# Selective state-space block followed by top-one routed expert layer

A Trainium2 kernel in raw Bass, and a series of changes to it. Each change is traced through the code, then its result is given.

The kernel processes eight blocks of 512 tokens; `body(b, p)` scans block b state by state while it prepares block b + 1 and finishes block b - 1. Each engine has its own instruction stream, and counting semaphores alone order the streams. PE writes the scan inputs into the `dv` banks, uses `bank[0]` and `bank[1]` for projections and transposes, and accumulates the state products into `ysum`; ACT computes the decays, DVE runs the scans and most products, and Pool takes one state in four. Finished rows are scattered to a region per expert in `rows_d`. After the blocks in program order, tiles of 128 rows are loaded into eight `f_row` buffers, pass through the expert whose weights lie in `w_all`, and are stored to `out_d` by indirect DMA.

## The inputs

The reference program's inputs, by name, type and shape:

~~~text
L0_attn_x: float32 [8, 512, 128]
L0_attn_in_proj_w: float32 [512, 128]
L0_attn_in_proj_b: float32 [512]
L0_attn_conv_w: float32 [256, 4]
L0_attn_conv_b: float32 [256]
L0_attn_A_log: float32 [16, 256]
L0_attn_D: float32 [256]
L0_attn_x_proj_w: float32 [96, 256]
L0_attn_dt_proj_w: float32 [256, 64]
L0_attn_dt_proj_b: float32 [256]
L0_attn_out_proj_w: float32 [128, 256]
L0_attn_out_proj_b: float32 [128]
L0_ffn_W1: float32 [8, 128, 512]
L0_ffn_b1: float32 [8, 512]
L0_ffn_W2: float32 [8, 512, 128]
L0_ffn_b2: float32 [8, 128]
L0_ffn_Wr: float32 [128, 8]
L0_ffn_br: float32 [8]
~~~

## The kernel

This version passes the check below. Parts that the changes do not touch are left out, as marked.

~~~python
import numpy as np
import concourse.bass as bass
import concourse.mybir as mybir
from contextlib import ExitStack
P = 128
NB, L, DM = 8, 512, 128
TILES = L // P
H, S, R = 2, 16, 64
DI = H * P
TAPS = 4
E, FF = 8, 512
FK = FF // P
TOK = NB * L
REGION = TOK + P
FU = 8
FTILES = TOK // P + E
EARLY = 2 * FU
assert EARLY * P <= (NB - 1) * L - E * (P - 1)
ROWS = E * REGION + (FTILES - TOK // P) * P
RW = 2 * DM + 2
NO_TOKEN = TOK
RANKS = 64
BW = P + 1
EW = FF + FK * DM + FK + DM
EPS = 1e-5
QUAD_A = (1.0093575430011281, -0.08225440736378242, -1.424741164592344, -2.3216937658543895)
QUAD_B = (1.106067408717108, 3.2574833956522826, 2.702115883781287, 0.43240884150072795)
LEAD = 0.0052325939439559314
PACK = [("ident", P), ("minus_half", TILES), ("eps", TILES), ("b_in", 2 * H), ("conv_w", H * TAPS), ("conv_b", H),
# ... lines 30 to 34 left out
AT, PACK_W = {}, 0
# ... lines 36 to 38 left out
FIRST = AT["w_in"][1]
GROUPS, TERMS = S // 4, 3
POOL_STATES = tuple(4 * g + 2 for g in range(GROUPS))
VEC_STATES = tuple(s for s in range(S) if s not in POOL_STATES)
NV, NP_ = len(VEC_STATES), len(POOL_STATES)
K_SLOT = (0, 1, 2, 1)
SUMS = 2 * GROUPS * TERMS
def vec_before(s):
    return sum(1 for q in VEC_STATES if q < s)
def pool_before(s):
    return sum(1 for q in POOL_STATES if q < s)
def early(n, m=1):
    return isinstance(n, int) and n < m
SP_PADS = 5
PADS_AT = 6
def after(k, c, n=1):
    return (k, c + n) if c + n < FU else (k + 1, c + n - FU)
def ahead(k, c):
    return (k, c - 1) if c else (k - 1, FU - 1)
def starts(k, c, n):
    return isinstance(k, int) and FU * k + c < n
def ends(k, c, n=1):
    return isinstance(k, int) and FU * k + c >= FTILES - n
def program(nc, x_d, pack_d, experts_d, out_d, c_scratch, rows_d):
    F32, I32 = mybir.dt.float32, mybir.dt.int32
    ALU, ACT, AX = mybir.AluOpType, mybir.ActivationFunctionType, mybir.AxisListType
    ctx = ExitStack()
    with ctx:
        def sb(name, shape, dt=F32):
            return ctx.enter_context(nc.sbuf_tensor(name, shape, dt))
        def sem(name):
            return ctx.enter_context(nc.semaphore(name))
        pack = sb("pack", [P, PACK_W])
        def const(name):
            return pack[:, AT[name][0]:AT[name][1]]
        ident, bidiag, before, ones = const("ident"), const("bidiag"), const("before"), const("ones")
        w_in, b_in = const("w_in"), const("b_in")
        conv_w = const("conv_w").rearrange("p (h k) -> p h k", h=H)
# ... lines 77 to 107 left out
        skip = [sb(f"skip{i}", [P, H, L]) for i in range(2)]
        dt = [sb(f"dt{i}", [P, H, L]) for i in range(2)]
        big = sb("big", [P, S * TILES * BW + S * L])
        delta = big[:, 0:S * TILES * BW].rearrange("p (s j c) -> p s j c", s=S, j=TILES)
# ... lines 112 to 114 left out
        k_st = [sb(f"k_st{i}", [P, H, L]) for i in range(3)]
        prod = [sb(f"prod{i}", [P, H, L]) for i in range(4)]
        y = sb("y", [P, H, L])
        x_res = sb("x_res", [P, TILES, DM])
        row = sb("row", [P, TILES, RW])
        stat2, mv2 = sb("stat2", [P, TILES, 6]), sb("mv2", [P, TILES, 2])
        var2, rstd2 = sb("var2", [P, TILES]), sb("rstd2", [P, TILES])
        xn2T = xnT
        logit, shifted, expd = (sb(n, [P, TILES, E]) for n in ("logit", "shifted", "expd"))
        top, chosen, zsum = (sb(n, [P, TILES]) for n in ("top", "chosen", "zsum"))
        is_top, cand = (sb(n, [P, TILES, E]) for n in ("is_top", "cand"))
        one_hot = sb("one_hot", [P, TILES + 1, E])
        slot_e, slot_m, slot = sb("slot_e", [P, TILES, E]), sb("slot_m", [P, TILES, E]), sb("slot", [P, TILES])
        slot_i = sb("slot_i", [P, TILES], I32)
        filled = sb("filled", [P, E])
        token = sb("token", [P, TILES])
        def flat(v):
            return v[:, :, :].rearrange("p h t -> p (h t)")
        plan_w = [0]
        def plan(width, dt=F32):
            at = plan_w[0]
            plan_w[0] += width
            v = flat(square[0])[0:1, at:at + width]
            return v if dt == F32 else v.bitcast(dt)
        STAGE = max(EARLY, FTILES - EARLY)
        count, n_tiles, end_tile, filled_i, jump = plan(E), plan(E), plan(E), plan(E, I32), plan(E)
        taken = plan(E + 1)
        full = plan(E * (TOK // P)).rearrange("p (e j) -> p e j", e=E)
# ... lines 143 to 154 left out
        bank = [ctx.enter_context(nc.psum_tensor(f"bank{i}", [P, L], F32)) for i in range(2)]
        dv = [[ctx.enter_context(nc.psum_tensor(f"dv{h}_{i}", [P, L], F32)) for i in range(2)] for h in range(H)]
        f_turn, f_hid = [dv[h][0] for h in range(2)], [dv[h][1] for h in range(2)]
        ysum = ctx.enter_context(nc.psum_tensor("ysum", [P, H, L], F32))
# ... lines 159 to 192 left out
        def _(sp):
# ... lines 194 to 207 left out
            def load_c(n, p, g):
                sp.wait_ge(c_stored, 16 * (n + 1))
                if not early(n):
                    sp.sem_inc(wait_carrier)
                    sp.wait_ge(prod_vec, NV * (n - 1) + vec_before(4 * g + 4))
                    sp.sem_inc(wait_carrier)
                    sp.wait_ge(prod_pool, NP_ * (n - 1) + pool_before(4 * g + 4))
                src = bass.AP(c_scratch.tensor, (p * S + 4 * g) * L, [[0, P], [1, 4 * L]])
                sp.dma_start(c_all[:, 4 * g:4 * g + 4, :].rearrange("p s t -> p (s t)"), src).then_inc(c_loaded[g], 16)
            def body(b, p, first=False, last=False):
                if not last:
                    load_x(b + 1, 1 - p)
                load_c(b, p, 3)
                if not first:
                    load_residual(b - 1)
                if not last:
                    store_c(b + 1, 1 - p)
                    for g in range(3):
                        load_c(b + 1, 1 - p, g)
# ... lines 227 to 233 left out
            with sp.Fori(0, (NB - 2) // 2) as i:
                body(2 * i + 1, 1)
                body(2 * i + 2, 0)
            body(NB - 1, 1, last=True)
            load_residual(NB - 1)
            def load_weights(e):
                states = min(S, -(-(e + 1) * EW // (TILES * BW)))
                sp.wait_ge(dv_ready, 32 * (NB - 1) + 2 * states)
                if (e + 1) * EW > S * TILES * BW:
                    c_states = -(-((e + 1) * EW - S * TILES * BW) // L)
                    sp.wait_ge(prod_vec, NV * (NB - 1) + vec_before(c_states))
                    sp.wait_ge(prod_pool, NP_ * (NB - 1) + pool_before(c_states))
                sp.dma_start(w_all[:, e, :], experts_d[e]).then_inc(w_loaded, 16)
            def load_rows(k, c):
                if not starts(k, c, FU):
                    sp.wait_ge(f_stored[c], 16 * k)
                    sp.sem_inc(wait_carrier)
                at = sp.value_load(t_row_i[0:1, bass.ds(FU * k + c, 1)], min_val=0, max_val=ROWS - P)
                sp.dma_start(f_row[c][:, :], rows_d[bass.ds(at, P), :]).then_inc(f_loaded[c], 16)
            for e in range(E):
                load_weights(e)
            sp.wait_ge(scattered, 64 * (NB - 1) + 16)
            sp.wait_ge(planned, 10)
            sp.sem_inc(wait_carrier)
            for c in range(FU):
                load_rows(0, c)
            for c in range(PADS_AT):
                load_rows(1, c)
            sp.wait_ge(ends_ready, 1)
            sp.sem_inc(wait_carrier)
            for e in range(SP_PADS):
                at = sp.value_load(filled_i[0:1, e:e + 1], min_val=e * REGION, max_val=e * REGION + TOK)
                sp.dma_start(rows_d[bass.ds(at, P), :], pad[:, :]).then_inc(padded, 16)
            for c in range(PADS_AT, FU):
                load_rows(1, c)
            sp.wait_ge(scattered, 64 * NB + 16)
            sp.wait_ge(padded, 16 * E)
# ... lines 271 to 277 left out
        def _(pe):
            def turn_xn(n):
                pe.wait_ge(xn_ready, n + 1)
                if not early(n):
                    pe.wait_ge(skip_ready, 2 * n)
                for j in range(TILES):
                    last = nc.tensor.transpose(bank[0][:, j * P:(j + 1) * P], xn[:, j, :], ident)
                last.then_inc(xn_turned, 1)
            def in_proj(n, m):
# ... lines 287 to 290 left out
                nc.tensor.matmul(bank[(m + 1) % 2][:, :], w_in[:, m * P:(m + 1) * P], xnT[:, :],
                                 start=True, stop=True).then_inc(in_done, 1)
            def out_proj(t, n):
                pe.wait_ge(yg_ready, t + 1)
# ... lines 295 to 310 left out
            def dt_proj(n, t, h):
# ... lines 312 to 314 left out
                nc.tensor.matmul(bank[h][:, :], dt_w[:, h * P:(h + 1) * P], x_dbl[0:R, :],
                                 start=True, stop=True).then_inc(dt_done, 1)
            def turn_xdbl(n):
                pe.wait_ge(dt_read, 2 * n + 1)
# ... lines 319 to 322 left out
            def turn_xc(n, part):
                if part == 0:
                    pe.wait_ge(dt_read, 2 * n + 2)
                else:
                    pe.wait_ge(xcT_ready, 2 * n + 1)
                for j in range(2):
                    for h in range(H):
                        at = j * DI + h * P
                        j0 = (2 * part + j) * P
                        last = nc.tensor.transpose(bank[1][:, at:at + P], xc[:, h, j0:j0 + P], ident)
                last.then_inc(xc_turned, 1)
# ... lines 334 to 343 left out
            def turn_bc(n, t):
                pe.wait_ge(bcmul_ready, n + 1)
                if t is not None:
                    pe.wait_ge(xn2T_ready, t + 1)
                for j in range(TILES):
                    last = nc.tensor.transpose(bank[0][0:S, j * P:(j + 1) * P], bc_mul[:, j, :], ident)
                last.then_inc(bc_turned, 1)
            def q_matmul(n, h):
                if h == 0:
                    pe.wait_ge(bcs_ready, n + 1)
                else:
                    pe.wait_ge(skip_ready, 2 * n + 1)
                nc.tensor.matmul(bank[0][:, :], inv_a_s[:, h * P:(h + 1) * P], bc_s[:, :],
                                 start=True, stop=True).then_inc(q_done, 1)
            def router(t, n):
                pe.wait_ge(xn2T_ready, t + 1)
                if n is not None:
                    pe.wait_ge(xcT_ready, 2 * n + 2)
                for j in range(TILES):
                    last = nc.tensor.matmul(bank[1][:, j * E:(j + 1) * E], xn2T[:, j * P:(j + 1) * P],
                                            const("w_r"), start=True, stop=True)
                last.then_inc(logit_done, 1)
            def ranks(t):
                pe.wait_ge(route, 7 * t + 6)
                hot = one_hot[:, :, :].rearrange("p j e -> p (j e)")
                nc.tensor.matmul(bank[1][:, RANKS:RANKS + (TILES + 1) * E], before, hot, start=True, stop=False,
                                 skip_group_check=True)
                for j in range(1, TILES + 1):
                    last = nc.tensor.matmul(bank[1][:, RANKS + j * E:RANKS + (TILES + 1) * E], ones,
                                            hot[:, 0:(TILES + 1 - j) * E], start=False, stop=(j == TILES),
                                            skip_group_check=True)
                last.then_inc(rank_done, 1)
            def difference(n, p, s, h):
                k = 32 * n + 2 * s + h
                if s % 4 == 0 and h == 0:
                    pe.wait_ge(delta_ready, 4 * n + s // 4 + 1)
                if s == 0 and h == 0:
                    pe.wait_ge(xcT_ready, 2 * n + 2)
                if not (early(n) and s < 2):
                    pe.wait_ge(scanned, k - 3)
                to = dv[h][s % 2]
                for j in range(TILES):
                    w = BW if j < TILES - 1 else P
                    last = nc.tensor.matmul(to[:, j * P:j * P + w], xcT[p][:, j, h * P:(h + 1) * P],
                                            delta[:, s, j, 0:w], start=(j == 0), stop=(j == TILES - 1),
                                            skip_group_check=True)
                last.then_inc(dv_ready, 1)
            def add_term(n, g, term):
                if term == 0:
                    pe.wait_ge(prod_pool, NP_ * n + g + 1)
                elif term == 1:
                    pe.wait_ge(pair_added, GROUPS * n + g + 1)
                else:
                    pe.wait_ge(prod_vec, NV * n + vec_before(4 * g + 4))
                if g == 0 and term == 0 and not early(n):
                    pe.wait_ge(y_ready, n)
                for h in range(H):
                    weights = ident if term == 1 else diag[:, h, g, term // 2, :]
                    nc.tensor.matmul(ysum[:, h, :], weights, prod[(2, 1, 3)[term]][:, h, :],
                                     start=(g == 0 and term == 0), stop=(g == GROUPS - 1 and term == 2),
                                     skip_group_check=True).then_inc(summed, 1)
            def body(b, p, first=False, last=False):
                n = None if last else b + 1
                t = None if first else b - 1
                for s in range(S):
                    ahead_of = (b, p, s + 1) if s < S - 1 else (n, 1 - p, 0)
                    if ahead_of[0] is not None:
                        difference(*ahead_of, 0)
                    if s >= 4 and s % 4 < TERMS:
                        add_term(b, s // 4 - 1, s % 4)
                    elif s < TERMS and not first:
                        add_term(b - 1, GROUPS - 1, s)
                    if ahead_of[0] is not None:
                        difference(*ahead_of, 1)
                    if n is not None and s == 2:
                        turn_xn(n)
                    if n is not None and s == 3:
                        in_proj(n, 0)
                        in_proj(n, 1)
                    if n is not None and s == 4:
                        in_proj(n, 2)
                        in_proj(n, 3)
                    if t is not None and s == (5 if last else 6):
                        out_proj(t, n)
                    if n is not None and s == 7:
                        x_projection(n)
                    if n is not None and s == 8:
                        dt_proj(n, t, 0)
                        dt_proj(n, t, 1)
                    if n is not None and s == 9:
                        turn_xdbl(n)
                        turn_xc(n, 0)
                    if t is not None and s == (8 if last else 10):
                        turn_xn2(t, n)
                    if n is not None and s == 10:
                        turn_xc(n, 1)
                    if n is not None and s == 11:
                        turn_bc(n, t)
                    if t is not None and s == (9 if last else 11):
                        router(t, n)
                    if n is not None and s == 12:
                        q_matmul(n, 0)
                    if t is not None and s == (10 if last else 13):
                        ranks(t)
                    if n is not None and s == 14:
                        q_matmul(n, 1)
            pe.wait_ge(first_loaded, 16)
            turn_xn(0)
            for m in range(4):
                in_proj(0, m)
            pe.wait_ge(rest_loaded, 16)
            x_projection(0)
            dt_proj(0, None, 0)
            dt_proj(0, None, 1)
            turn_xdbl(0)
            turn_xc(0, 0)
            turn_xc(0, 1)
            turn_bc(0, None)
            pe.wait_ge(setup, 9)
            q_matmul(0, 0)
            difference(0, 0, 0, 0)
            difference(0, 0, 0, 1)
            q_matmul(0, 1)
            body(0, 0, first=True)
            with pe.Fori(0, (NB - 2) // 2) as i:
                body(2 * i + 1, 1)
                body(2 * i + 2, 0)
            body(NB - 1, 1, last=True)
            def turn_row(k, c):
                i = FU * k + c
                pe.wait_ge(f_loaded[c], 16 * (k + 1))
                if starts(k, c, 2):
                    pe.wait_ge(scanned, 32 * NB - 2)
                else:
                    pe.wait_ge(f_xT_ready, i - 1)
                nc.tensor.transpose(f_turn[c % 2][:, 0:P], f_row[c][:, 0:DM], ident).then_inc(f_turned, 1)
            def hidden(k, c):
                i = FU * k + c
# ... lines 482 to 511 left out
                    if starts(k, c, FU):
                        if c == 1:
                            out_proj(NB - 1, None)
                        if c == 4:
                            turn_xn2(NB - 1, None)
                        if c == 5:
                            router(NB - 1, None)
                        if c == 6:
                            ranks(NB - 1)
            add_term(NB - 1, GROUPS - 1, 1)
            turn_row(0, 0)
            turn_row(0, 1)
            add_term(NB - 1, GROUPS - 1, 0)
            add_term(NB - 1, GROUPS - 1, 2)
            for k in range(EARLY // FU):
                tiles(k)
            with pe.Fori(EARLY // FU, FTILES // FU - 1) as k:
                tiles(k)
            tiles(FTILES // FU - 1)
            mlp_out(FTILES // FU - 1, FU - 1)
        @block.scalar
        def _(act):
            def copy_xnT(n):
                act.wait_ge(xn_turned, n + 1)
                if not early(n):
                    act.wait_ge(in_done, 4 * n)
                nc.scalar.activation(xnT[:, :], bank[0][:, :], ACT.Copy).then_inc(xnT_ready, 1)
            def read_in_proj(n, m):
                act.wait_ge(in_done, 4 * n + m + 1)
# ... lines 541 to 564 left out
            def copy_xdbl(n):
                act.wait_ge(xdbl_done, n + 1)
                if not early(n):
                    act.wait_ge(xdbl_turned, n)
                    act.wait_ge(c_stored, 16 * n)
                nc.scalar.activation(x_dbl[:, :], bank[0][0:R + 2 * S, :], ACT.Copy).then_inc(xdbl_ready, 1)
            def copy_xcT(n, p, part):
                act.wait_ge(xc_turned, 2 * n + part + 1)
                if part == 0 and not early(n, 2):
                    act.wait_ge(dv_ready, 32 * (n - 1))
                to = xcT[p][:, 2 * part:2 * part + 2, :].rearrange("p j d -> p (j d)")
                nc.scalar.activation(to, bank[1][:, :], ACT.Copy).then_inc(xcT_ready, 1)
            def softplus_parts(n, h):
                act.wait_ge(dt_done, 2 * n + h + 1)
# ... lines 579 to 587 left out
            def softplus_square(n, i):
                if i == 0:
                    act.wait_ge(yexp_ready, n + 1)
                if not (isinstance(n, int) and n == 0 and i < 2):
                    act.wait_ge(poly_step, 5 * n + i - 1 if i >= 2 else 5 * n)
                qa = const("quad_a")[:, i:i + 1]
                nc.scalar.activation(square[i % 2][:, :, :], y_exp[:, :, :], ACT.Square,
                                     bias=qa).then_inc(square_ready, 1)
            def copy_bc(n):
                act.wait_ge(bc_turned, n + 1)
                if not early(n):
                    act.wait_ge(q_done, 2 * n)
                nc.scalar.activation(bc_s[:, :], bank[0][0:S, :], ACT.Copy).then_inc(bcs_ready, 1)
            def copy_xn2T(t):
                act.wait_ge(xn2_turned, t + 1)
                nc.scalar.activation(xn2T[:, :], bank[0][:, :], ACT.Copy).then_inc(xn2T_ready, 1)
            def exp_logits(t):
                act.wait_ge(route, 7 * t + 7)
                nc.scalar.activation(expd[:, :, :], shifted[:, :, :], ACT.Exp).then_inc(expd_ready, 1)
            def decay(n, p, s, h):
                k = 32 * n + 2 * s + h
                if s == 0 and h == 0:
                    act.wait_ge(poly_step, 5 * n + 5)
                if not (isinstance(n, int) and k < 4):
                    act.wait_ge(scanned, k - 3)
                at = h * S + s
                nc.scalar.activation(a_bar[(2 * s + h) % 4][:, :], dt[p][:, h, :], ACT.Exp,
                                     scale=neg_a[:, at:at + 1]).then_inc(abar_ready, 1)
            def body(b, p, first=False, last=False):
                n = None if last else b + 1
                t = None if first else b - 1
                for s in range(S):
                    for h in range(H):
                        if s < S - 1:
                            decay(b, p, s + 1, h)
                        elif not last:
                            decay(n, 1 - p, 0, h)
                    if n is not None and s == 2:
                        copy_xnT(n)
                    if n is not None and s == 3:
                        read_in_proj(n, 0)
                        read_in_proj(n, 1)
                    if n is not None and s == 4:
                        read_in_proj(n, 2)
                        read_in_proj(n, 3)
                        tanh_of_z(n)
                    if n is not None and s == 6:
                        tanh_of_conv(n)
                    if n is not None and s == 7:
                        copy_xdbl(n)
                    if n is not None and s == 8:
                        softplus_parts(n, 0)
                        softplus_parts(n, 1)
                    if t is not None and s == (8 if last else 10):
                        copy_xn2T(t)
                    if n is not None and s == 9:
                        copy_xcT(n, 1 - p, 0)
                        softplus_exp(n)
                        softplus_square(n, 0)
                    if n is not None and s == 10:
                        copy_xcT(n, 1 - p, 1)
                        softplus_square(n, 1)
                    if n is not None and s == 11:
                        copy_bc(n)
                        softplus_square(n, 2)
                    if t is not None and s == (10 if last else 12):
                        exp_logits(t)
                    if n is not None and s == 12:
                        softplus_square(n, 3)
# ... lines 657 to 667 left out
            tanh_of_conv(0)
            copy_xdbl(0)
            softplus_parts(0, 0)
            softplus_parts(0, 1)
            softplus_exp(0)
            softplus_square(0, 0)
            softplus_square(0, 1)
            copy_xcT(0, 0, 0)
            copy_xcT(0, 0, 1)
            copy_bc(0)
            softplus_square(0, 2)
            softplus_square(0, 3)
            act.wait_ge(setup, 9)
            decay(0, 0, 0, 0)
            decay(0, 0, 0, 1)
            body(0, 0, first=True)
            with act.Fori(0, (NB - 2) // 2) as i:
                body(2 * i + 1, 1)
                body(2 * i + 2, 0)
            body(NB - 1, 1, last=True)
            def gelu(k, c):
                i = FU * k + c
# ... lines 690 to 727 left out
        def _(dve):
            def statistics(n, p):
                dve.wait_ge(x_loaded, 16 * (n + 1))
                for j in range(TILES):
                    last = nc.vector.bn_stats(stat1[:, j, :], x_in[p][:, j, :])
                last.then_inc(stats1, 1)
                dve.wait_ge(stats1, n + 1)
                dve.sem_inc(wait_carrier)
                for j in range(TILES):
                    last = nc.vector.bn_aggr(mv1[:, j, :], stat1[:, j, :])
                last.then_inc(mv1_ready, 1)
            def normalise(n, p):
                dve.wait_ge(rstd1_ready, n + 1)
                if not early(n):
                    dve.wait_ge(xn_turned, n)
                for j in range(TILES):
                    last = nc.vector.tensor_scalar(xn[:, j, :], x_in[p][:, j, :], mv1[:, j, 0:1],
                                                   rstd1[:, j:j + 1], ALU.subtract, ALU.mult)
                last.then_inc(xn_ready, 1)
# ... lines 747 to 768 left out
            def copy_bcT(n):
# ... lines 770 to 777 left out
                nc.vector.tensor_tensor(bc_mul[:, :, :], bc_T[:, :, 0:S], bc_T[:, :, S:],
                                        ALU.mult).then_inc(bcmul_ready, 1)
            def skip_term(n, p, h):
                dve.wait_ge(q_done, 2 * n + h + 1)
                if not early(n, 2):
                    dve.wait_ge(y_ready, n - 1)
                nc.vector.scalar_tensor_tensor(skip[p][:, h, :], bank[0][:, :], neg_d[:, h:h + 1],
                                               xc[:, h, :], ALU.add, ALU.mult).then_inc(skip_ready, 1)
            def softplus_poly(n, p, i):
                if i < 4:
                    dve.wait_ge(square_ready, 4 * n + i + 1)
                if i == 0:
                    nc.vector.scalar_tensor_tensor(poly[:, :, :], square[0][:, :, :], QUAD_B[0], y_exp[:, :, :],
                                                   ALU.add, ALU.mult).then_inc(poly_step, 1)
                elif i < 4:
                    dve.wait_ge(poly_step, 5 * n + i)
                    nc.vector.scalar_tensor_tensor(poly[:, :, :], square[i % 2][:, :, :], QUAD_B[i], poly[:, :, :],
                                                   ALU.add, ALU.mult).then_inc(poly_step, 1)
                else:
                    dve.wait_ge(poly_step, 5 * n + i)
                    if not early(n, 2):
                        dve.wait_ge(abar_ready, 32 * (n - 1))
                    nc.vector.scalar_tensor_tensor(dt[p][:, :, :], poly[:, :, :], LEAD, relu_p[:, :, :],
                                                   ALU.mult, ALU.add).then_inc(poly_step, 1)
            def scan(n, s, h):
# ... lines 803 to 805 left out
                if h == 0:
                    back = (4, 2, 4, 2)[s % 4]
                    m, before_s = (n, s - back) if s >= back else (n - 1, S + s - back)
                    if not (isinstance(m, int) and m < 0):
                        if before_s in POOL_STATES:
                            dve.wait_ge(prod_pool, NP_ * m + pool_before(before_s + 1))
                        else:
                            dve.wait_ge(prod_vec, NV * m + vec_before(before_s + 1))
                nc.vector.tensor_tensor_scan(k_st[K_SLOT[s % 4]][:, h, :], dv[h][s % 2][:, :],
                                             a_bar[(2 * s + h) % 4][:, :], 0.0, ALU.add, ALU.mult).then_inc(scanned, 1)
            def times_c(n, s):
                dve.wait_ge(scanned, 32 * n + 2 * s + 2)
                if s % 4 == 0:
                    dve.wait_ge(c_loaded[s // 4], 16 * (n + 1))
                g = s // 4
                if not (early(n) and g == 0):
                    if s % 4 == 0:
                        dve.wait_ge(pair_added, GROUPS * n + g)
                    else:
                        dve.wait_ge(summed, SUMS * n + 2 * TERMS * g - (2 if s % 4 == 1 else 0))
                if s % 4 == 3:
                    nc.vector.tensor_tensor(prod[3][:, :, :], k_st[K_SLOT[3]][:, :, :],
                                            c_all[:, s:s + 1, :].to_broadcast([P, H, L]), ALU.mult).then_inc(prod_vec, 1)
                    return
                for h in range(H):
                    at = h * S + s
                    last = nc.vector.scalar_tensor_tensor(prod[s % 4][:, h, :], k_st[K_SLOT[s % 4]][:, h, :],
                                                          inv_a[:, at:at + 1], c_all[:, s, :], ALU.mult, ALU.mult)
                last.then_inc(prod_vec, 1)
            def finish_y(t, p):
                dve.wait_ge(summed, SUMS * (t + 1))
                nc.vector.tensor_tensor(y[:, :, :], ysum[:, :, :], skip[p][:, :, :],
                                        ALU.subtract).then_inc(y_ready, 1)
            def residual(t):
                dve.wait_ge(out_done, t + 1)
                dve.wait_ge(res_ready, t + 1)
                dve.wait_ge(scattered, 64 * t + 16)
                nc.vector.tensor_tensor(row[:, :, DM:2 * DM], bank[1][:, :].rearrange("p (j d) -> p j d", j=TILES),
                                        x_res[:, :, :], ALU.add).then_inc(x1_ready, 1)
            def residual_moments(t):
# ... lines 846 to 883 left out
            def place(t):
# ... lines 885 to 888 left out
                dve.wait_ge(placed, 9 * t + 1)
                nc.vector.tensor_tensor(filled[:, :], bank[1][:, RANKS + TILES * E:RANKS + (TILES + 1) * E], filled[:, :], ALU.add).then_inc(placed, 1)
                nc.vector.tensor_tensor(slot_m[:, :, :], slot_e[:, :, :], one_hot[:, 0:TILES, :], ALU.mult).then_inc(placed, 1)
                dve.wait_ge(placed, 9 * t + 3)
                nc.vector.tensor_reduce(slot[:, :], slot_m[:, :, :], AX.X, ALU.add).then_inc(placed, 1)
# ... lines 894 to 898 left out
                nc.vector.reciprocal(row[:, :, 2 * DM], zsum[:, :]).then_inc(placed, 1)
                nc.vector.tensor_copy(row[:, :, :].bitcast(I32)[:, :, 2 * DM + 1], token[:, :]).then_inc(placed, 1)
                dve.wait_ge(placed, 9 * t + 8)
                nc.vector.tensor_scalar(token[:, :], token[:, :], float(L), None, ALU.add).then_inc(placed, 1)
# ... lines 903 to 959 left out
            def count_taken():
                nc.vector.tensor_scalar(taken[:, 0:E], end_tile[:, :], float(EARLY), None, ALU.min).then_inc(early_ends, 1)
                dve.wait_ge(early_ends, 1)
                nc.vector.tensor_copy(end_tile[:, :], taken[:, 0:E]).then_inc(early_ends, 1)
                dve.wait_ge(early_ends, 2)
                nc.vector.tensor_tensor(taken[:, 1:E], end_tile[:, 1:E], end_tile[:, 0:E - 1],
                                        ALU.subtract).then_inc(early_ends, 1)
                dve.wait_ge(early_ends, 3)
            def body(b, p, first=False, last=False):
                n = None if last else b + 1
                t = None if first else b - 1
                q = 1 - p
                for s in range(S):
                    if s == 0 and t is not None:
                        times_c(b - 1, S - 1)
                    scan(b, s, 0)
                    scan(b, s, 1)
                    if s >= 1 and s - 1 in VEC_STATES:
                        times_c(b, s - 1)
                    if n is not None and s == 1:
                        normalise(n, q)
                    if n is not None and s in (4, 5):
                        convolve(n, 3 * s - 12)
                        convolve(n, 3 * s - 11)
                    if t is not None and s == (6 if last else 7):
                        residual(t)
                    if t is not None and s == (7 if last else 8):
                        residual_moments(t)
                    if n is not None and s == 11:
# ... lines 989 to 991 left out
                    if n is not None and s == 13:
                        skip_term(n, q, 0)
                    if t is not None and not last and s == 15:
                        place(t)
# ... lines 996 to 999 left out
                        plan_counts(0)
                    if last and s == 12:
                        plan_passed(0)
                    if last and s == 13:
                        plan_rows(0)
                    if last and s == 14:
                        count_taken()
                    if n is not None and s == 15:
                        skip_term(n, q, 1)
                    if n is not None and s == 0:
                        statistics(n, q)
                    if t is not None and s == 2:
                        finish_y(t, q)
                    if n is not None and s in (4, 5):
                        convolve(n, 3 * s - 10)
                    if n is not None and s == 6:
                        silu_conv(n)
                    if n is not None and s == 7:
                        silu_z(n, q)
# ... lines 1019 to 1031 left out
            nc.vector.memset(zero8[:, :], 0.0)
            nc.vector.memset(one_hot[:, TILES, :], 0.0)
            statistics(0, 0)
            dve.wait_ge(first_loaded, 16)
            normalise(0, 0)
            nc.vector.tensor_scalar(half_bin[:, :], b_in, 0.5, None, ALU.mult).then_inc(setup, 1)
            nc.vector.tensor_scalar(const("conv_w"), const("conv_w"), 0.5, None, ALU.mult).then_inc(setup, 1)
            nc.vector.tensor_scalar(conv_b, conv_b, 0.5, None, ALU.mult).then_inc(setup, 1)
            dve.wait_ge(setup, 3)
            for h in range(H):
                last = nc.vector.scalar_tensor_tensor(conv_in[:, h:h + 1], b_in[:, h:h + 1], conv_w[:, h, TAPS - 1:],
                                                      conv_b[:, h:h + 1], ALU.mult, ALU.add)
            last.then_inc(setup, 1)
            dve.wait_ge(rest_loaded, 16)
            nc.vector.tensor_copy(filled[:, :], const("region_at"))
            nc.vector.tensor_copy(token[:, :], const("token")).then_inc(setup, 1)
            dve.wait_ge(setup_a, 1)
            nc.vector.tensor_scalar(tiny_a[:, :], neg_a[:, :], 1e-6, None, ALU.is_lt)
            nc.vector.tensor_scalar(tiny_s[:, :], inv_a_s[:, :], 1e-6, None, ALU.is_lt)
            nc.vector.tensor_scalar(neg_d[:, :], d_skip, -1.0, None, ALU.mult).then_inc(setup, 1)
            dve.wait_ge(setup, 6)
            nc.vector.scalar_tensor_tensor(inv_a[:, :], tiny_a[:, :], 1.0, neg_a[:, :], ALU.subtract, ALU.mult)
            nc.vector.scalar_tensor_tensor(inv_a_s[:, :], tiny_s[:, :], 1.0, inv_a_s[:, :],
                                           ALU.subtract, ALU.mult).then_inc(setup, 1)
# ... lines 1056 to 1063 left out
            def diagonals(i):
                for h in range(H):
                    for g in range(GROUPS):
                        at = h * S + 4 * g + 2 + i
                        last = nc.vector.tensor_scalar(diag[:, h, g, i, :], ident, inv_a[:, at:at + 1], None, ALU.mult)
                last.then_inc(setup, 1)
            diagonals(0)
            for m in range(6):
                convolve(0, m)
            silu_z(0, 0)
            silu_conv(0)
            diagonals(1)
            copy_bcT(0)
            for i in range(4):
                softplus_poly(0, 0, i)
            softplus_poly(0, 0, 4)
            skip_term(0, 0, 0)
            skip_term(0, 0, 1)
            body(0, 0, first=True)
            with dve.Fori(0, (NB - 2) // 2) as i:
                body(2 * i + 1, 1)
                body(2 * i + 2, 0)
            body(NB - 1, 1, last=True)
            def take_weights(k, c):
                i = FU * k + c
                e = dve.value_load(t_exp_i[0:1, bass.ds(i, 1)], min_val=0, max_val=E - 1)
                if not starts(k, c, 2):
# ... lines 1091 to 1138 left out
        def _(pool):
            def rstd(n):
                pool.wait_ge(mv1_ready, n + 1)
                nc.gpsimd.tensor_tensor(var1[:, :], mv1[:, :, 1], const("eps"), ALU.add).then_inc(var1_ready, 1)
                pool.wait_ge(var1_ready, n + 1)
                if not early(n):
                    pool.wait_ge(xn_ready, n)
                nc.gpsimd.tensor_tensor(rstd1[:, :], var1[:, :], const("minus_half"), ALU.pow).then_inc(rstd1_ready, 1)
# ... lines 1147 to 1160 left out
            def times_c(n, s):
                pool.wait_ge(scanned, 32 * n + 2 * s + 2)
                pool.wait_ge(c_loaded[s // 4], 16 * (n + 1))
                if not (early(n) and s < 4):
                    pool.wait_ge(summed, SUMS * n + 2 * TERMS * (s // 4) - 4)
                nc.gpsimd.tensor_tensor(prod[2][:, :, :], k_st[2][:, :, :],
                                        c_all[:, s:s + 1, :].to_broadcast([P, H, L]), ALU.mult).then_inc(prod_pool, 1)
            def add_pair(n, g):
                pool.wait_ge(prod_vec, NV * n + vec_before(4 * g + 2))
                if not (early(n) and g == 0):
                    pool.wait_ge(summed, SUMS * n + 2 * TERMS * g - 2)
                nc.gpsimd.tensor_tensor(prod[1][:, :, :], prod[0][:, :, :], prod[1][:, :, :],
                                        ALU.add).then_inc(pair_added, 1)
# ... lines 1174 to 1182 left out
            def scatter(t):
# ... lines 1184 to 1186 left out
                for j in range(TILES):
                    nc.gpsimd.indirect_dma_start(rows_d, bass.IndirectOffsetOnAxis(ap=slot_i[:, j:j + 1], axis=0),
                                                 row[:, j, :], None, bounds_check=ROWS - 1,
                                                 oob_is_err=False).then_inc(scattered, 16)
            def body(b, p, first=False, last=False):
                n = None if last else b + 1
                t = None if first else b - 1
                for s in range(S):
                    if s % 4 == 3:
                        times_c(b, s - 1)
                    if s == (14 if last and s >= 12 else 4 * (s // 4) + 3):
                        add_pair(b, s // 4)
                    if n is not None and s == 1:
                        rstd(n)
                    if t is not None and s == 3:
                        times_gate(t, 1 - p)
                        residual_bias(t)
                    if t is not None and s == 4:
                        build_delta(b, 3)
                    if t is not None and s == (7 if last else 9):
                        rstd_2(t)
                    if n is not None and s in (10, 12, 13):
                        build_delta(n, (10, 12, 13).index(s))
                    if t is not None and s == (11 if last else 15):
                        scatter(t)
            nc.gpsimd.memset(pad[:, :], 0.0).then_inc(pad_zero, 1)
            pool.wait_ge(pad_zero, 1)
            nc.gpsimd.memset(pad[:, :].bitcast(I32)[:, 2 * DM + 1:], NO_TOKEN).then_inc(s_pad_ready, 1)
            pool.wait_ge(s_pad_ready, 1)
            pool.dma_start(rows_d[E * REGION:ROWS, :].rearrange("(c q) w -> q c w", q=P),
# ... lines 1217 to 1228 left out
            def store_rows(k, c):
                pool.wait_ge(combined, FU * k + c + 1)
                pool.sem_inc(wait_carrier)
                nc.gpsimd.indirect_dma_start(
                    out_d, bass.IndirectOffsetOnAxis(ap=f_row[c][:, :].bitcast(I32)[:, 2 * DM + 1:], axis=0),
                    f_out[c], None, bounds_check=TOK - 1, oob_is_err=False).then_inc(f_stored[c], 16)
            def tiles(k):
                for c in range(FU):
# ... lines 1237 to 1253 left out
    def rows(v):
        return np.broadcast_to(np.asarray(v, f), (P, len(v)))
# ... lines 1256 to 1285 left out
def kernel(**inputs):
# ... lines 1287 to 1297 left out
    args = [nc.dram_tensor(n, v.shape, f32, kind="ExternalInput").ap() for n, v in arrays.items()]
    out = nc.dram_tensor("out", (TOK, DM), f32, kind="ExternalOutput").ap()
    c_scratch = nc.dram_tensor("c_scratch", (2, S, L), f32, kind="Internal").ap()
    rows_d = nc.dram_tensor("rows_d", (ROWS, RW), f32, kind="Internal").ap()
# ... lines 1302 to 1305 left out
~~~

## The check

Each version is built for the chip and then run in the instruction-level simulator with its race detector on. The run must end, and the outputs must be finite and agree with the reference within bounds. A version can fail by a data race (a PSUM bank conflict among them), a semaphore race, a deadlock, NaN or inf, wrong values, a read of memory that it has not written, or a refusal by the build. The simulator fills memory that was never written with NaN and refuses most reads of bytes that still belong to an earlier tile.

## Change 1, to the kernel above

~~~diff
--- before.py
+++ after.py
@@ -255,7 +255,11 @@
             sp.wait_ge(scattered, 64 * (NB - 1) + 16)
             sp.wait_ge(planned, 10)
             sp.sem_inc(wait_carrier)
-            for c in range(FU):
+            for c in range(2):
+                load_rows(0, c)
+            for e in range(E - 2, E):
+                load_weights(e)
+            for c in range(2, FU):
                 load_rows(0, c)
             for c in range(PADS_AT):
                 load_rows(1, c)
~~~

On the SP queue, the change issues load_weights(E - 2) and load_weights(E - 1) between load_rows(0, 1) and load_rows(0, 2), leaving the earlier loop over range(E) as it stands. Two things are to be checked: whether each write into w_all[:, e, :] is ordered against every other access of those bytes, and whether each w_loaded count waited on implies that the expert it stands for has landed.

`load_weights(e)` copies `experts_d[e]` into `w_all[:, e, :]`, and `for e in range(E):` already covers experts 6 and 7, so each is now copied twice. For e = 6, `(e + 1) * EW` is 7 · 1156 = 8092, below `S * TILES * BW` = 8256, so the call's only wait is `dv_ready` at 224 + 32 = 256. The second call repeats that wait, which is already met. Between the calls SP waits on `scattered` and `planned`, neither of which `load_weights` raises; nothing there waits on `w_loaded`.

The Trainium skill, in "DMA: Bandwidth & Descriptors", says that DMAs of one queue may finish writing out of order and that only a completion semaphore orders them. The second write of `w_all[:, 6, :]` therefore races with the first. Both carry the same bytes, so this overlap alone would not harm a chip; it breaks the check's rule.

As for `w_loaded`, ten copies raise it to 160, so 128 no longer implies eight landed experts. That second fault concerns later readers; the write pair is met first, when SP issues the repeat.

Verdict: it fails with a data race.

Result: the version failed with a data race.

~~~text
RaceCondition: Single-core race (core 0)
WRITE(big) without proper synchronization with prior op WRITE(big) that updates w_loaded to 112, but this WRITE only waited on w_loaded >= 0. Both are SDMA packets (numbered per (queue, engine) ring, over the whole run, in the order their producers registered them): prior is packets on HWDGE queue of SP (qSPDynamicHW) engines 0,1,2,3,4,5,6,7,8,9,10,11,12,13,14,15 (#64 on engine 0); current is packets on HWDGE queue of SP (qSPDynamicHW) engines 0,1,2,3,4,5,6,7,8,9,10,11,12,13,14,15 (#68 on engine 0): same ring (engine 0), but no packet from #64 up to (not including) #68 carries DMB or WB, and a [cut]
[cut]
~~~

## Change 2, to the kernel above

~~~diff
--- before.py
+++ after.py
@@ -60,7 +60,7 @@
 def ends(k, c, n=1):
     return isinstance(k, int) and FU * k + c >= FTILES - n
 def program(nc, x_d, pack_d, experts_d, out_d, c_scratch, rows_d):
-    F32, I32 = mybir.dt.float32, mybir.dt.int32
+    F32, I32, BF16 = mybir.dt.float32, mybir.dt.int32, mybir.dt.bfloat16
     ALU, ACT, AX = mybir.AluOpType, mybir.ActivationFunctionType, mybir.AxisListType
     ctx = ExitStack()
     with ctx:
@@ -123,7 +123,8 @@
         logit, shifted, expd = (sb(n, [P, TILES, E]) for n in ("logit", "shifted", "expd"))
         top, chosen, zsum = (sb(n, [P, TILES]) for n in ("top", "chosen", "zsum"))
         is_top, cand = (sb(n, [P, TILES, E]) for n in ("is_top", "cand"))
-        one_hot = sb("one_hot", [P, TILES + 1, E])
+        one_hot = sb("one_hot", [P, TILES + 1, E], BF16)
+        count_w = sb("count_w", [P, 2, P], BF16)
         slot_e, slot_m, slot = sb("slot_e", [P, TILES, E]), sb("slot_m", [P, TILES, E]), sb("slot", [P, TILES])
         slot_i = sb("slot_i", [P, TILES], I32)
         filled = sb("filled", [P, E])
@@ -250,12 +251,16 @@
                     sp.sem_inc(wait_carrier)
                 at = sp.value_load(t_row_i[0:1, bass.ds(FU * k + c, 1)], min_val=0, max_val=ROWS - P)
                 sp.dma_start(f_row[c][:, :], rows_d[bass.ds(at, P), :]).then_inc(f_loaded[c], 16)
-            for e in range(E):
+            for e in range(E - 2):
                 load_weights(e)
             sp.wait_ge(scattered, 64 * (NB - 1) + 16)
             sp.wait_ge(planned, 10)
             sp.sem_inc(wait_carrier)
-            for c in range(FU):
+            for c in range(2):
+                load_rows(0, c)
+            for e in range(E - 2, E):
+                load_weights(e)
+            for c in range(2, FU):
                 load_rows(0, c)
             for c in range(PADS_AT):
                 load_rows(1, c)
@@ -366,10 +371,10 @@
             def ranks(t):
                 pe.wait_ge(route, 7 * t + 6)
                 hot = one_hot[:, :, :].rearrange("p j e -> p (j e)")
-                nc.tensor.matmul(bank[1][:, RANKS:RANKS + (TILES + 1) * E], before, hot, start=True, stop=False,
+                nc.tensor.matmul(bank[1][:, RANKS:RANKS + (TILES + 1) * E], count_w[:, 0, :], hot, start=True, stop=False,
                                  skip_group_check=True)
                 for j in range(1, TILES + 1):
-                    last = nc.tensor.matmul(bank[1][:, RANKS + j * E:RANKS + (TILES + 1) * E], ones,
+                    last = nc.tensor.matmul(bank[1][:, RANKS + j * E:RANKS + (TILES + 1) * E], count_w[:, 1, :],
                                             hot[:, 0:(TILES + 1 - j) * E], start=False, stop=(j == TILES),
                                             skip_group_check=True)
                 last.then_inc(rank_done, 1)
@@ -415,6 +420,8 @@
                         add_term(b - 1, GROUPS - 1, s)
                     if ahead_of[0] is not None:
                         difference(*ahead_of, 1)
+                    if first and s == 0:
+                        q_matmul(0, 1)
                     if n is not None and s == 2:
                         turn_xn(n)
                     if n is not None and s == 3:
@@ -459,11 +466,10 @@
             turn_xc(0, 0)
             turn_xc(0, 1)
             turn_bc(0, None)
+            difference(0, 0, 0, 0)
+            difference(0, 0, 0, 1)
             pe.wait_ge(setup, 9)
             q_matmul(0, 0)
-            difference(0, 0, 0, 0)
-            difference(0, 0, 0, 1)
-            q_matmul(0, 1)
             body(0, 0, first=True)
             with pe.Fori(0, (NB - 2) // 2) as i:
                 body(2 * i + 1, 1)
@@ -518,7 +524,11 @@
                             router(NB - 1, None)
                         if c == 6:
                             ranks(NB - 1)
-            add_term(NB - 1, GROUPS - 1, 1)
+            for i in range(2):
+                pe.wait_ge(prod_vec, NV * (NB - 1) + vec_before(S - 4 + i + 1))
+                for h in range(H):
+                    nc.tensor.matmul(ysum[:, h, :], ident, prod[i][:, h, :], start=False, stop=False,
+                                     skip_group_check=True).then_inc(summed, 1)
             turn_row(0, 0)
             turn_row(0, 1)
             add_term(NB - 1, GROUPS - 1, 0)
@@ -674,9 +684,9 @@
             softplus_square(0, 1)
             copy_xcT(0, 0, 0)
             copy_xcT(0, 0, 1)
-            copy_bc(0)
             softplus_square(0, 2)
             softplus_square(0, 3)
+            copy_bc(0)
             act.wait_ge(setup, 9)
             decay(0, 0, 0, 0)
             decay(0, 0, 0, 1)
@@ -833,7 +843,7 @@
                                                           inv_a[:, at:at + 1], c_all[:, s, :], ALU.mult, ALU.mult)
                 last.then_inc(prod_vec, 1)
             def finish_y(t, p):
-                dve.wait_ge(summed, SUMS * (t + 1))
+                dve.wait_ge(summed, SUMS * (t + 1) + (2 if isinstance(t, int) and t == NB - 1 else 0))
                 nc.vector.tensor_tensor(y[:, :, :], ysum[:, :, :], skip[p][:, :, :],
                                         ALU.subtract).then_inc(y_ready, 1)
             def residual(t):
@@ -976,6 +986,8 @@
                     scan(b, s, 1)
                     if s >= 1 and s - 1 in VEC_STATES:
                         times_c(b, s - 1)
+                    if first and s < 2:
+                        skip_term(0, 0, s)
                     if n is not None and s == 1:
                         normalise(n, q)
                     if n is not None and s in (4, 5):
@@ -1043,6 +1055,8 @@
                                                       conv_b[:, h:h + 1], ALU.mult, ALU.add)
             last.then_inc(setup, 1)
             dve.wait_ge(rest_loaded, 16)
+            nc.vector.tensor_copy(count_w[:, 0, :], before)
+            nc.vector.tensor_copy(count_w[:, 1, :], ones)
             nc.vector.tensor_copy(filled[:, :], const("region_at"))
             nc.vector.tensor_copy(token[:, :], const("token")).then_inc(setup, 1)
             dve.wait_ge(setup_a, 1)
@@ -1077,8 +1091,6 @@
             for i in range(4):
                 softplus_poly(0, 0, i)
             softplus_poly(0, 0, 4)
-            skip_term(0, 0, 0)
-            skip_term(0, 0, 1)
             body(0, 0, first=True)
             with dve.Fori(0, (NB - 2) // 2) as i:
                 body(2 * i + 1, 1)
@@ -1194,7 +1206,7 @@
                 for s in range(S):
                     if s % 4 == 3:
                         times_c(b, s - 1)
-                    if s == (14 if last and s >= 12 else 4 * (s // 4) + 3):
+                    if s % 4 == 3 and not (last and s == S - 1):
                         add_pair(b, s // 4)
                     if n is not None and s == 1:
                         rstd(n)
~~~

The change makes the rank matmuls bf16, loads the last two experts later, reorders the first block's q_matmul, skip_term and copy_bc, and sums the last pair on pe. Two things are to be checked: whether bank[0] passes between q_matmul, skip_term and turn_xn(1) without overlap or circular wait, and whether ysum receives prod[0] and prod[1] once each before finish_y's summed count is reached.

`copy_bc` reads what `turn_bc(0, None)` left in `bank[0]` and raises `bcs_ready` to 1, for which `q_matmul(0, 0)` waits. `skip_term(0, 0, 0)` waits for `q_done` 1 and raises `skip_ready` to 1; `q_matmul(0, 1)` waits for that 1, `skip_term(0, 0, 1)` for `q_done` 2, and `turn_xn(1)` for `skip_ready` 2. Each write follows the previous read. DVE's scans of states 0 and 1 precede these skips, and PE issues their `difference` calls before the matching `q_matmul`. `copy_bc(0)`, now behind the squares, needs `poly_step` only up to 2, from polynomials that never touch `bank[0]`. No circle forms. The last two `load_weights` calls keep their waits and their `w_loaded` counts, behind waits that `load_rows(0, 0)` already needed, and masks of zeros and ones are exact in bf16.

Pool leaves out `add_pair` at step 15 of the last block, so `prod[0]` and `prod[1]` keep states 12 and 13. PE waits for `prod_vec` 84 + 10 = 94 and 84 + 11 = 95, the counts those products raise, and adds each once through `ident` with `start=False`. `summed` reaches 168 + 18 for earlier groups, plus 4 here and 4 for terms 0 and 2: 194. `finish_y` waits for 24 · 8 + 2 = 194.

Verdict: it passes the check.

Result: the version passed the check.

## Change 3, on top of change 2

~~~diff
--- before.py
+++ after.py
@@ -1018,6 +1018,8 @@
                         count_taken()
                     if n is not None and s == 15:
                         skip_term(n, q, 1)
+                    if first and s < 2:
+                        skip_term(0, 0, s)
                     if n is not None and s == 0:
                         statistics(n, q)
                     if t is not None and s == 2:
~~~

The change adds, in the dve body, a call of skip_term(0, 0, s) for s below 2 of the first block, placed just before statistics. Two things are to be checked: whether skip_ready rises by exactly two per block, as the waits in turn_xn and q_matmul assume, and whether bank[0] still holds the matching q_matmul result, with no write in flight, at every skip_term read.

In the version it starts from, the dve body already calls `skip_term(0, 0, s)` for `first and s < 2`, right after the scans and `times_c`. The added lines call it again in the same steps, so block 0 raises `skip_ready` by 4, where `turn_xn(1)` expects 2. The two calls of step 0 already reach 2, before half 1 is read.

`q_matmul(0, 1)` waits for `skip_ready` 1, which the first call gives. PE may then overwrite `bank[0]` while the repeat of half 0 still reads it; that would harm a chip.

A third place is met sooner: the destination. At step 0 no printed line issues anything between the two calls except the repeat's wait for `q_done` 1, already met. Both write `skip[0][:, 0, :]`, and no wait on `skip_ready` stands between them on DVE. The Trainium skill, in "VectorE: DVE Perf Modes", says the drain between two ops is no visibility fence. The second write is unordered against the first, and it directly follows it, whereas PE's overwrite needs the first call's completion. The repeat is thus a data race on `skip[0]`.

Verdict: it fails with a data race.

Result: the version failed with a data race.

~~~text
RaceCondition: Single-core race (core 0)
WRITE(skip0) without proper synchronization with prior op WRITE(skip0) which is DVE instruction #68, but this WRITE is only synchronized with DVE instructions through #65.
Prior Instruction I-3887 : DVE TensorScalarPtr wait:S[q_done]>=1 out=[dt.float32@skip0_set:[[1024, 128], [1, 512]]] in=[dt.float32@bank0_set:[[512, 128], [1, 512]], dt.float32@neg_d_set:[[2, 128], [1, 1]], dt.float32@xc_set:[[1024, 128], [1, 512]]] op0=AluOpType.add reverse0=False op1=AluOpType.mult reverse1=False apply_transpose=False is_tensor_scalar_addr=False is_scalar_tensor_tensor=True is_tensor_tensor_scan=False negate_second_output=False  update:S[skip_ready]++1
[cut]
~~~
